# A change to a kernel

A Trainium2 kernel in raw Bass. Each change is traced through the code before it is run; then its result is given, and at the end why.

## The inputs

From the reference program:

~~~python
kernel_name = 'mk_dlrm_tower_d1_rec_r8_147a77'
~~~

The reference program's inputs, by name, type and shape:

~~~text
dense_ctx: float32 [512, 16]
ids: int32 [512, 16]
tbl_0: float32 [1250, 256]
tbl_1: float32 [1250, 256]
tbl_2: float32 [12500, 256]
tbl_3: float32 [1000, 256]
tbl_4: float32 [12500, 256]
tbl_5: float32 [1250, 256]
tbl_6: float32 [12500, 256]
tbl_7: float32 [1000, 256]
tbl_8: float32 [1250, 256]
tbl_9: float32 [1250, 256]
tbl_10: float32 [1250, 256]
tbl_11: float32 [12500, 256]
tbl_12: float32 [12500, 256]
tbl_13: float32 [1250, 256]
tbl_14: float32 [12500, 256]
tbl_15: float32 [12500, 256]
W_top1: float32 [64, 512]
b_top1: float32 [512]
W_top2: float32 [512, 256]
b_top2: float32 [256]
W_top3: float32 [256, 1]
L0_rec_Ws: float32 [3, 16, 256]
L0_rec_bs: float32 [3, 16]
~~~

## The kernel

This version passes the check below.

~~~python
from contextlib import ExitStack
import numpy as np
import concourse.bass as bass
from concourse import mybir
F32 = mybir.dt.float32
I32 = mybir.dt.int32
ACT = mybir.ActivationFunctionType
AX = mybir.AxisListType
ALU = mybir.AluOpType
B, F, E = 512, 16, 256
P = 128
GB = P // F
NT = 4
UB = NT * GB
NU = B // UB
NV = 2
NPR = 4
EH = 64
NC = E // EH
NQ = 2
HB = UB // NQ
HC = P
CB = 2
SB = NQ * CB
NJ = 4
TR = P // NJ
PAIRS = F * (F - 1) // 2
COLS = PAIRS + F
YC = CB * COLS
NS = NU + 1
H1, H2 = 512, 256
HC1, HC2 = H1 // P, H2 // P
ROWS = 96
KROWS = ROWS + F + 1
VOCAB = [1250, 1250, 12500, 1000, 12500, 1250, 12500, 1000, 1250, 1250, 1250, 12500, 12500, 1250,
         12500, 12500]
FIRST_PAIR = {8: 0, 4: 64, 2: 96, 1: 112}
ROOT_HALF = float(np.sqrt(np.float32(0.5)))
POOL_FIRST = 2
POOL_ROWS = {9: 5, 14: 5, NU - 1: 8}
STAGES = [(s, l) for s in range(NU + 1) for l in range(2) if 0 <= s - l < NU]
ACT_SHARE = {(NU - 2, 0): 2, (NU - 1, 1): 3, (NU, 1): 3, (NU - 3, 1): 0, (NU - 2, 1): 0}
FOLDS = [(NU - 3, 1), (NU - 2, 1)]
DVE_SUMS = [(NU - 2, 0), (NU - 1, 1), (NU, 1)]
ACT_SUMS = STAGES[:STAGES.index((NU - 4, 0))] + [
    (NU - 4, 0), (NU - 3, 0), (NU - 2, 0), (NU - 4, 1), (NU - 1, 0), (NU - 1, 1), (NU, 1)]
PIECES = [(NU - 2, 0), (NU - 2, 1), (NU - 1, 0), (NU - 1, 1), (NU, None)]
PIECE_BLOCKS = [(0, SB), (SB, 2 * SB), (0, CB), (CB, 2 * SB), (SB, 2 * SB)]
PC = 4
NK = NU // PC
PW = PC * UB
LAST = NK - 1
FLOW = 2
FIRST = 7
LOOP = range(3, FIRST)
TOWER_LOOP = range(FIRST, NU - 1)
def pool_rows(n):
    return POOL_ROWS.get(n, 4) if n >= POOL_FIRST else 0
def act_share(half):
    return ACT_SHARE.get(half, SB)
def build(nc, table, ids, vocab, ident, mask_g, spread, sel, w0, w1l, w2l, b0row, bias,
          w1, w2, b2, w3, b2row, w3row, dense, out):
    ctx = ExitStack()
    with ctx:
        def sb(name, shape, dt=F32):
            return ctx.enter_context(nc.sbuf_tensor(name, shape, dt))
        def pb(name, shape):
            return ctx.enter_context(nc.psum_tensor(name, shape, F32))
        def sem(name):
            return ctx.enter_context(nc.semaphore(name))
        ids_sb = sb("ids_sb", [P, B // GB], I32)
        vocab_sb = sb("vocab_sb", [P, 3])
        idf = sb("idf", [P, B // GB])
        idw = sb("idw", [P, B // GB])
        idx = sb("idx", [P, B // GB], I32)
        X = sb("X", [P, NV, NT, E])
        XT = sb("XT", [P, NV, NQ, NC, HC])
        PR = sb("PR", [P, 2, NQ, NC, GB, COLS])
        U = sb("U", [P, (NS + 2) * 2 * SB * F])
        zz = sb("zz", [P, 2, NS + 1, SB])
        z2 = sb("z2", [P, NU, SB])
        zx = sb("zx", [P, 2 * SB, F])
        prod = sb("prod", [P, NPR, 2 * SB, F, F])
        ident_sb = sb("ident_sb", [P, P])
        mask_g_sb = sb("mask_g_sb", [P, F])
        spread_sb = sb("spread_sb", [P, P])
        sel_sb = sb("sel_sb", [P, P // F, TR])
        w0_sb = sb("w0_sb", [P, NC, TR])
        w1l_sb = sb("w1l_sb", [P, NC, TR])
        w2l_sb = sb("w2l_sb", [P, NC, TR])
        b0row_sb = sb("b0row_sb", [1, TR])
        minus_half = sb("minus_half", [1, CB * F])
        bias_sb = sb("bias_sb", [P, 3])
        floor_sb = sb("floor_sb", [P, 3])
        lifted_sb = sb("lifted_sb", [P, 3])
        bias2 = sb("bias2", [P, 1])
        w1_sb = sb("w1_sb", [KROWS, H1])
        w2_sb = sb("w2_sb", [P, HC1, H2])
        b2_sb = sb("b2_sb", [P, HC2])
        w3_sb = sb("w3_sb", [P, HC2])
        H = sb("H", [KROWS, B])
        h1 = sb("h1", [P, 2, HC1, PW])
        h2 = sb("h2", [P, HC2, PW])
        b2row_sb = sb("b2row_sb", [1, H2])
        ones = sb("ones", [1, PW])
        zeros = sb("zeros", [P, P])
        w3row_sb = sb("w3row_sb", [P, H2])
        weighted = sb("weighted", [P, H2])
        y_last = sb("y_last", [PW, 1])
        y_sb = sb("y_sb", [1, B])
        rows = nc.dram_tensor("sums_rows", (NK, 3, P, PC * SB), F32, kind="Internal").ap()
        T = pb("T", [P, 2, NQ, NC, HC])
        Y = pb("Y", [P, 2, 512])
        YD = pb("YD", [P, 512])
        ZB = pb("ZB", [P, 512])
        zb = ZB[:, 0:2 * SB * F].rearrange("q (b g) -> q b g", g=F)
        mask_g_ps = ZB[:, P:P + F]
        ids_in = sem("ids_in")
        vocab_in = sem("vocab_in")
        ident_in = sem("ident_in")
        bias_in = sem("bias_in")
        spread_in = sem("spread_in")
        consts_in = sem("consts_in")
        weights_in = sem("weights_in")
        dense_in = sem("dense_in")
        index_ready = sem("index_ready")
        dve_step = sem("dve_step")
        bias2_ready = sem("bias2_ready")
        floors_ready = sem("floors_ready")
        minus_half_ready = sem("minus_half_ready")
        gathered = [[sem(f"gathered{v}{q}") for q in range(NQ)] for v in range(NV)]
        transposed = sem("transposed")
        xt_ready = sem("xt_ready")
        squared = sem("squared")
        dve_products = sem("dve_products")
        pool_products = sem("pool_products")
        u_ready = sem("u_ready")
        u_read = sem("u_read")
        y_ready = sem("y_ready")
        z0_ready = sem("z0_ready")
        mask_ready = sem("mask_ready")
        zx_ready = sem("zx_ready")
        zb_ready = sem("zb_ready")
        prod_ready = sem("prod_ready")
        act_summed = sem("act_summed")
        dve_summed = sem("dve_summed")
        pool_step = sem("pool_step")
        relu_ready = sem("relu_ready")
        folded = sem("folded")
        fold_summed = sem("fold_summed")
        zeroed = sem("zeroed")
        zeros_ready = sem("zeros_ready")
        h_in = sem("h_in")
        sums_out = [sem(f"sums_out{k}") for k in range(NK)]
        h_last_in = sem("h_last_in")
        selected = sem("selected")
        hidden1 = sem("hidden1")
        hidden2 = sem("hidden2")
        output = sem("output")
        h_ready = sem("h_ready")
        h1_ready = sem("h1_ready")
        h1_dve = sem("h1_dve")
        h2_dve = sem("h2_dve")
        last_done = sem("last_done")
        h2_ready = sem("h2_ready")
        y_done = sem("y_done")
        stored = sem("stored")
        def wait(eng, s, value):
            if not isinstance(value, int) or value > 0:
                eng.wait_ge(s, value)
        def halves_filled(n):
            return NQ * (n + 1)
        def dve_done(n, h=NQ - 1):
            if isinstance(n, int) and n <= 0:
                return 1 + h if n == 0 else 0
            return n + 2 + h + (n - NU + 2) if isinstance(n, int) and n >= NU - 2 else n + 2
        def pool_done(n, h=NQ - 1):
            return NQ * (n - POOL_FIRST) + h + 1
        def stage_blocks(s):
            return (SB if s == NU else 0), (SB if s == 0 else 2 * SB)
        def outer_done(half, part=0):
            return STAGES.index(half) + 1 + (STAGES.index(half) > STAGES.index((NU - 1, 0))) + part
        def piece(s, part=None):
            return NU - 1 + PIECES.index((s, part)) if isinstance(s, int) and s >= NU - 2 else s + 1
        def piece_blocks(s, part=None):
            return PIECE_BLOCKS[PIECES.index((s, part))] if s >= NU - 2 else stage_blocks(s)
        def wait_sums(eng, half):
            if half in ACT_SUMS:
                eng.wait_ge(act_summed, ACT_SUMS.index(half) + 1)
            if half in DVE_SUMS:
                eng.wait_ge(dve_summed, DVE_SUMS.index(half) + 1)
            if half in FOLDS:
                eng.wait_ge(fold_summed, FOLDS.index(half) + 1)
        def sum_to(half):
            s, l = half
            return zz[:, 1, s + 1, :] if l == 0 else z2[:, s - 1, :]
        def sums_of(k):
            n0, n1 = PC * k, PC * (k + 1)
            return zz[:, 0, n0:n1, :], zz[:, 1, n0 + 1:n1 + 1, :], z2[:, n0:n1, :]
        def stage_u(s):
            return U[:, s * P:(s + 1) * P].rearrange("q (b f) -> q b f", f=F)
        T_bank = [[T[:, p, q, :, :].rearrange("q c n -> q (c n)") for q in range(NQ)]
                  for p in range(2)]
        def zb_of(s, part=None):
            if isinstance(s, int) and s >= NU - 2 and part != 1:
                return T_bank[0][0][:, 0:P].rearrange("q (b g) -> q b g", g=F)
            return zb
        def u_psum(l):
            return YD[:, SB * F * l:SB * F * (l + 1)]
        def hidden1_psum(k, half):
            bank = (YD[:, P:], YD[:, P:]) if k < FLOW else (YD[:, P:], T_bank[1][1]) if k < LAST else \
                (Y[:, 1, :], YD[:, P:])
            return bank[half][:, 0:2 * PW].rearrange("q (c n) -> q c n", n=PW)
        def hidden2_psum(k, c):
            return YD[:, P + PW * c:P + PW * (c + 1)] if k < FLOW else T_bank[1][0][:, PW * c:PW * (c + 1)]
        def output_psum(k):
            return YD[0:1, 3 * P:4 * P] if k < FLOW else T_bank[0][1][0:1, P * k:P * (k + 1)]
        def selected_psum(k, l):
            bank = Y[:, 0, 0:PW] if k == LAST else T_bank[1][0][:, 2 * PW:3 * PW]
            return bank[TR * l:TR * (l + 1), :]
        last_psum = T_bank[1][1][:, 2 * PW:2 * PW + H2]
        def h1_of(k, c):
            return h1[:, 1 if k == LAST else 0, c, :]
        def columns(k):
            return slice(PW * k, PW * (k + 1)) if isinstance(k, int) else bass.ds(PW * k, PW)
        block = ctx.enter_context(nc.Block())
        @block.sync
        def _(sp):
            sp.dma_start(ids_sb[:], ids).then_inc(ids_in, 16)
            sp.dma_start(ident_sb[:], ident).then_inc(ident_in, 16)
            sp.dma_start(bias_sb[:], bias).then_inc(bias_in, 16)
            for tile, src in ((w1l_sb, w1l), (w2l_sb, w2l), (w0_sb, w0), (mask_g_sb, mask_g),
                              (b0row_sb, b0row)):
                sp.dma_start(tile[:], src).then_inc(consts_in, 16)
            sp.wait_ge(xt_ready, 1)
            sp.dma_start(spread_sb[:], spread).then_inc(spread_in, 16)
            sp.wait_ge(xt_ready, 2 * NQ)
            for tile, src in ((sel_sb, sel), (w1_sb, w1), (w2_sb, w2), (b2_sb, b2), (w3_sb, w3),
                              (b2row_sb, b2row), (w3row_sb, w3row)):
                sp.dma_start(tile[:], src).then_inc(weights_in, 16)
            sp.dma_start(H[ROWS:KROWS, :], dense).then_inc(dense_in, 16)
            sp.wait_ge(zeroed, 1)
            def to_rows(k, l, landed):
                sp.dma_start(rows[k, l].rearrange("p (n b) -> p n b", b=SB), sums_of(k)[l])\
                    .then_inc(sums_out[k], 16)
                sp.wait_ge(sums_out[k], 16 * (l + 1))
                sp.dma_start(H[TR * l:TR * l + F, PW * k:PW * (k + 1)].rearrange("q (g i) -> q g i", g=P // F),
                             rows[k, l].rearrange("(g q) i -> q g i", q=F)).then_inc(landed, 16)
            for k in range(NK):
                sp.wait_ge(z0_ready, 2 * PC * (k + 1))
                to_rows(k, 0, h_in if k < LAST else h_last_in)
                if k < LAST:
                    wait_sums(sp, (PC * (k + 1) - 1, 0))
                    to_rows(k, 1, h_in)
                if k < FLOW:
                    wait_sums(sp, (PC * (k + 1), 1))
                    to_rows(k, 2, h_in)
            sp.wait_ge(y_done, LAST)
            sp.dma_start(out, y_sb[:]).then_inc(stored, 16)
            sp.wait_ge(stored, 16)
        def multiply(eng, pr, x0, x1, rect):
            h, f0, f1 = rect
            first = FIRST_PAIR[h]
            pr = pr[:, :, first:first + F // 2 * h].rearrange("q n (k f g) -> q n k f g", f=h, g=h)
            if (f0, f1) == (0, h):
                pr = pr.rearrange("q n k f g -> q n k (f g)")
            else:
                pr = pr[:, :, 0, f0:f1, :]
            x0 = x0.rearrange("q (n f x) -> q n f x", f=2 * h, x=1)[:, :, f0:f1, :]
            x1 = x1.rearrange("q (n x g) -> q n x g", g=2 * h, x=1)[:, :, :, h:2 * h]
            shape = [P, x0.shape[1], f1 - f0, h]
            return eng.tensor_tensor(pr, x0.broadcast_to(shape), x1.broadcast_to(shape), ALU.mult)
        def views(n, qs):
            if len(qs) == NQ:
                return (PR[:, n % 2, :, :, :, :].rearrange("q h c b s -> q (h c b) s"),
                        T[:, n % 2, :, :, :].rearrange("q h c n -> q (h c n)"),
                        XT[:, n % NV, :, :, :].rearrange("q h c n -> q (h c n)"))
            h = qs[0]
            return (PR[:, n % 2, h, :, :, :].rearrange("q c b s -> q (c b) s"),
                    T[:, n % 2, h, :, :].rearrange("q c n -> q (c n)"),
                    XT[:, n % NV, h, :, :].rearrange("q c n -> q (c n)"))
        @block.gpsimd
        def _(pool):
            def gather(n):
                wait(pool, transposed, halves_filled(n - NV))
                for g in range(NT):
                    pool.indirect_dma_start(
                        out=X[:, n % NV, g, :], out_offset=None, in_=table,
                        in_offset=bass.IndirectOffsetOnAxis(
                            ap=idx[:, NT * n + g:NT * n + g + 1], axis=0),
                    ).then_inc(gathered[n % NV][g // 2], 16)
            pool.wait_ge(index_ready, 1)
            gather(0)
            pool.wait_ge(index_ready, 2)
            for n in range(1, POOL_FIRST + 2):
                gather(n)
            for n in range(POOL_FIRST, NU):
                for q in range(NQ):
                    wait(pool, y_ready, 2 * (n - 2) + q + 1)
                    pool.wait_ge(xt_ready, NQ * n + q + 1)
                    pr, _, x = views(n, [q])
                    multiply(nc.gpsimd, pr, x, x, (8, 0, pool_rows(n))).then_inc(pool_products, 1)
                    if q == 0 and n < NU - 2:
                        gather(n + 2)
            pool.wait_ge(bias_in, 16)
            step = 0
            for s, l in FOLDS:
                b0 = act_share((s, l))
                q = prod[:, s % NPR, SB * l + b0:SB * (l + 1), :, :].rearrange("q b f g -> q b (f g)")
                if (s, l) != FOLDS[0]:
                    pool.wait_ge(prod_ready, outer_done((s, l)))
                    pool.tensor_scalar(q, q, bias_sb[:, l + 1:l + 2], 0.0, ALU.add, ALU.max)\
                        .then_inc(pool_step, 1)
                    step += 1
                    pool.wait_ge(pool_step, step)
                else:
                    pool.wait_ge(relu_ready, 1)
                pool.tensor_tensor(q[:, :, 0:P], q[:, :, 0:P], q[:, :, P:2 * P], ALU.add)\
                    .then_inc(pool_step, 1)
                step += 1
                pool.wait_ge(pool_step, step)
                pool.tensor_tensor(q[:, :, 0:P // 2], q[:, :, 0:P // 2], q[:, :, P // 2:P], ALU.add)\
                    .then_inc(folded, 1)
        @block.scalar
        def _(act):
            def fill(n, qs=(0, 1)):
                act.wait_ge(transposed, NQ * n + qs[-1] + 1)
                wait(act, dve_products, dve_done(n - NV))
                wait(act, pool_products, pool_done(n - NV))
                wait(act, u_ready, n - NV + 1)
                _, t, x = views(n, qs)
                act.activation(x, t, ACT.Copy).then_inc(xt_ready, len(qs))
            def square(n):
                wait(act, y_ready, 2 * (n - 1))
                act.wait_ge(xt_ready, halves_filled(n))
                pr, _, x = views(n, (0, 1))
                act.activation(pr[:, :, PAIRS:COLS], x.rearrange("q (n f) -> q n f", f=F), ACT.Square,
                               scale=ROOT_HALF).then_inc(squared, 1)
            def read_u(n, l=None):
                at = n * P
                act.wait_ge(u_ready, n + 1 + (l or 0))
                if l is not None:
                    at += 3 * SB * F * l
                    act.activation(U[:, at:at + SB * F], u_psum(l), ACT.Copy).then_inc(u_read, 1)
                    return
                act.activation(U[:, at:at + 3 * P].rearrange("q (k w) -> q k w", k=2)[:, :, 0:SB * F],
                               YD[:, 0:P].rearrange("q (k w) -> q k w", k=2), ACT.Copy)\
                    .then_inc(u_read, 1)
            def sum_y(n, h):
                act.wait_ge(y_ready, 2 * n + h + 1)
                for b in range(CB):
                    y = Y[:, h, b * COLS:(b + 1) * COLS]
                    k = CB * h + b
                    last = act.activation(y, y, ACT.Relu, bias=bias2[:], scale=2.0,
                                          accum_out=zz[:, 0, n, k:k + 1])
                last.then_inc(z0_ready, 1)
            def sum_prod(half, part=None):
                s, l = half
                mine = range(act_share(half))
                act.wait_ge(prod_ready, outer_done(half))
                for b in part or mine:
                    if half == (NU - 1, 0) and b >= CB:
                        act.wait_ge(prod_ready, outer_done(half, 1))
                    q = prod[:, s % NPR, SB * l + b, :, :]
                    last = act.activation(q, q, ACT.Relu, bias=bias_sb[:, l + 1:l + 2],
                                          accum_out=sum_to(half)[:, b:b + 1])
                if b == mine[-1]:
                    last.then_inc(act_summed, 1)
            def relu_prod(half):
                s, l = half
                act.wait_ge(prod_ready, outer_done(half))
                q = prod[:, s % NPR, SB * l + act_share(half):SB * (l + 1), :, :]
                act.activation(q, q, ACT.Relu, bias=bias_sb[:, l + 1:l + 2]).then_inc(relu_ready, 1)
            def read_hidden1(k, half):
                act.wait_ge(hidden1, 2 * k + half + 1)
                act.activation(h1[:, 1 if k == LAST else 0, 2 * half:2 * half + 2, :], hidden1_psum(k, half),
                               ACT.Relu).then_inc(h1_ready, 1)
            def read_hidden2(k, c):
                act.wait_ge(hidden2, 2 * k + c + 1)
                act.activation(h2[:, c, :], hidden2_psum(k, c), ACT.Relu, bias=b2_sb[:, c:c + 1])\
                    .then_inc(h2_ready, 1)
            def read_selected(k, l):
                act.wait_ge(selected, 1 + (l if k == LAST else 0))
                act.activation(H[TR * l:TR * (l + 1), columns(k)], selected_psum(k, l), ACT.Copy)\
                    .then_inc(h_ready, 1)
            def read_output(k):
                act.wait_ge(output, k + 1)
                act.activation(y_sb[:, columns(k)], output_psum(k), ACT.Copy).then_inc(y_done, 1)
            def read_between(n):
                k, part = (n - FIRST) // PC, (n - FIRST) % PC
                if 0 <= k < FLOW and part in (1, 2):
                    (read_hidden1(k, 1) if part == 1 else read_hidden2(k, 1))
            def read_behind(n):
                k, part = (n - FIRST) // PC, (n - FIRST) % PC
                if 0 <= k < FLOW and part < 3:
                    act.wait_ge(u_ready, n + 1)
                    (read_hidden1(k, 0) if part == 0 else read_hidden2(k, 0) if part == 1 else read_output(k))
            act.dma_start(vocab_sb[:], vocab).then_inc(vocab_in, 16)
            fill(0, (0,))
            fill(0, (1,))
            act.wait_ge(bias_in, 16)
            act.wait_ge(bias2_ready, 1)
            for n in range(NU - 1):
                if n >= 1:
                    read_behind(n - 1)
                    read_u(n - 1)
                if n == FIRST:
                    act.wait_ge(weights_in, 16 * 7)
                if n >= 1:
                    sum_y(n - 1, 0)
                if n >= 2:
                    fill(n + 1)
                read_between(n)
                square(n)
                if n == 0:
                    fill(1, (0,))
                    fill(1, (1,))
                if n >= 1:
                    sum_y(n - 1, 1)
                if n == 1:
                    fill(2)
                for half in STAGES:
                    if half[0] == n - 2 and half != (NU - 4, 1):
                        sum_prod(half)
            read_u(NU - 2)
            sum_prod((NU - 4, 1), [0])
            square(NU - 1)
            sum_y(NU - 2, 0)
            sum_prod((NU - 4, 1), [1])
            sum_prod((NU - 3, 0), [0])
            sum_y(NU - 2, 1)
            read_u(NU - 1, 0)
            sum_prod((NU - 3, 0), [1, 2, 3])
            sum_prod((NU - 4, 1), [2])
            sum_y(NU - 1, 0)
            relu_prod((NU - 3, 1))
            sum_prod((NU - 2, 0))
            sum_prod((NU - 4, 1), [3])
            sum_y(NU - 1, 1)
            read_u(NU - 1, 1)
            read_selected(LAST - 1, 2)
            sum_prod((NU - 1, 0))
            read_hidden1(LAST - 1, 0)
            read_hidden1(LAST - 1, 1)
            sum_prod((NU - 1, 1))
            sum_prod((NU, 1))
            read_selected(LAST, 1)
            read_selected(LAST, 2)
            for c in range(2):
                act.wait_ge(hidden1, 2 * LAST + 1)
                act.activation(h1_of(LAST, c), hidden1_psum(LAST, 0)[:, c, :], ACT.Relu).then_inc(h1_ready, 1)
            act.wait_ge(output, LAST + 1)
            act.activation(y_sb[:, PW * (LAST - 1):B], T_bank[0][1][0:1, P * (LAST - 1):P * (LAST + 1)], ACT.Copy)\
                .then_inc(y_done, 1)
        @block.vector
        def _(dve):
            chain = [0]
            def link(ins):
                chain[0] += 1
                ins.then_inc(dve_step, 1)
                dve.wait_ge(dve_step, chain[0])
            dve.memset(zeros[:], 0.0).then_inc(zeros_ready, 1)
            dve.wait_ge(ids_in, 16)
            dve.wait_ge(vocab_in, 16)
            for cols in (slice(0, NT), slice(NT, B // GB)):
                link(dve.tensor_scalar(idw[:, cols], ids_sb[:, cols], 0.0, vocab_sb[:, 0:1], ALU.is_lt,
                                       ALU.mult))
                link(dve.scalar_tensor_tensor(out=idf[:, cols], in0=idw[:, cols],
                                              scalar=vocab_sb[:, 1:2], in1=ids_sb[:, cols],
                                              op0=ALU.add, op1=ALU.add))
                dve.tensor_scalar(idx[:, cols], idf[:, cols], vocab_sb[:, 1:2], vocab_sb[:, 2:3],
                                  ALU.max, ALU.min).then_inc(index_ready, 1)
            dve.memset(minus_half[:], -0.5).then_inc(minus_half_ready, 1)
            dve.memset(ones[:], 1.0).then_inc(minus_half_ready, 1)
            dve.memset(H[0:ROWS, :], 0.0).then_inc(zeroed, 1)
            link(dve.memset(zz[:, 1, 0, :], 0.0))
            dve.wait_ge(bias_in, 16)
            dve.tensor_scalar(bias2[:], bias_sb[:, 0:1], 2.0, None, ALU.mult)\
                .then_inc(bias2_ready, 1)
            dve.tensor_scalar(floor_sb[:], bias_sb[:], -1.0, None, ALU.mult).then_inc(floors_ready, 1)
            dve.tensor_scalar(lifted_sb[:], bias_sb[:], float(F * F), None, ALU.mult)\
                .then_inc(floors_ready, 1)
            dve.wait_ge(floors_ready, 2)
            def spread_z(s, part=None):
                b0, b1 = piece_blocks(s, part)
                if s < NU and b0 < SB:
                    dve.wait_ge(z0_ready, 2 * s + (1 if b1 == CB else 2))
                if s >= 1 and b1 > SB:
                    wait_sums(dve, (s - 1, 0))
                wait(dve, zb_ready, s if part is None and s < NU else
                     max(piece(*p) for p, (c0, c1) in zip([(NU - 3, None)] + PIECES, [(0, 2 * SB)] + PIECE_BLOCKS)
                         if c0 < b1 and b0 < c1 and piece(*p) < piece(s, part)))
                mask = mask_g_sb[:] if (s, part) == (NU - 1, 0) else mask_g_ps
                if (b0, b1) == (0, 2 * SB):
                    shape = [P, 2, SB, F]
                    last = dve.tensor_tensor(
                        zx.rearrange("q (l b) g -> q l b g", l=2),
                        zz[:, :, s, :].rearrange("q l (b x) -> q l b x", x=1).broadcast_to(shape),
                        mask.rearrange("q (x y g) -> q x y g", x=1, y=1).broadcast_to(shape), ALU.mult)
                else:
                    for l in range(2):
                        c0, c1 = max(b0, SB * l), min(b1, SB * (l + 1))
                        if c0 < c1:
                            last = dve.tensor_tensor(
                                zx[:, c0:c1, :],
                                zz[:, l, s, c0 - SB * l:c1 - SB * l].rearrange("q (b x) -> q b x", x=1)
                                .broadcast_to([P, c1 - c0, F]),
                                mask.rearrange("q (x g) -> q x g", x=1).broadcast_to([P, c1 - c0, F]),
                                ALU.mult)
                last.then_inc(zx_ready, 1)
            def outer(s, ls, part=None):
                for half in STAGES:
                    if half[0] == s - NPR:
                        wait_sums(dve, half)
                dve.wait_ge(zb_ready, piece(s, part))
                dve.wait_ge(u_read, s + 1)
                b0, b1 = SB * ls[0], SB * (ls[-1] + 1)
                if s == NU - 1 and ls == [0]:
                    b0, b1 = CB * part, CB * (part + 1)
                nb = b1 - b0
                dve.tensor_tensor(
                    prod[:, s % NPR, b0:b1, :, :],
                    stage_u(s)[:, b0:b1, :].rearrange("q b (f x) -> q b f x", x=1)
                    .broadcast_to([P, nb, F, F]),
                    zb_of(s, part)[:, b0:b1, :].rearrange("q b (x g) -> q b x g", x=1)
                    .broadcast_to([P, nb, F, F]), ALU.mult).then_inc(prod_ready, len(ls))
            def sum_prod(half):
                s, l = half
                dve.wait_ge(prod_ready, outer_done(half))
                for b in range(act_share(half), SB):
                    q = prod[:, s % NPR, SB * l + b, :, :].rearrange("q f g -> q (f g)")
                    last = dve.tensor_scalar(q, q, floor_sb[:, l + 1:l + 2], lifted_sb[:, l + 1:l + 2],
                                             ALU.max, ALU.add, accum_out=sum_to(half)[:, b:b + 1])
                last.then_inc(dve_summed, 1)
            def sum_fold(half):
                s, l = half
                b0 = act_share(half)
                dve.wait_ge(folded, FOLDS.index(half) + 1)
                q = prod[:, s % NPR, SB * l + b0:SB * (l + 1), :, :].rearrange("q b f g -> q b (f g)")
                dve.tensor_reduce(sum_to(half)[:, b0:SB], q[:, :, 0:P // 2], axis=AX.X, op=ALU.add)\
                    .then_inc(fold_summed, 1)
            def products(n, qs, rect):
                pr, t, x = views(n, qs)
                return multiply(nc.vector, pr, t, x, rect)
            for n in range(NU):
                wait(dve, y_ready, 2 * (n - 1))
                left = [(8, pool_rows(n), 8)] if pool_rows(n) < 8 else []
                if n == 0:
                    for q in range(NQ):
                        dve.wait_ge(xt_ready, q + 1)
                        for rect in [(4, 0, 4)] + left + [(2, 0, 2), (1, 0, 1)]:
                            last = products(n, [q], rect)
                        last.then_inc(dve_products, 1)
                elif n < NU - 2:
                    if n == 2:
                        dve.wait_ge(mask_ready, 1)
                        spread_z(0)
                    dve.wait_ge(xt_ready, halves_filled(n))
                    for rect in left:
                        products(n, [0, 1], rect)
                    if n > 2:
                        spread_z(n - 2)
                    products(n, [0, 1], (4, 0, 4))
                    if n >= 2:
                        outer(n - 2, [0] if n == 2 else [0, 1])
                    products(n, [0, 1], (2, 0, 2))
                    products(n, [0, 1], (1, 0, 1)).then_inc(dve_products, 1)
                elif n == NU - 2:
                    dve.wait_ge(xt_ready, halves_filled(n))
                    for rect in left + [(4, 0, 4)]:
                        products(n, [0], rect)
                    spread_z(n - 2)
                    products(n, [0], (2, 0, 2))
                    products(n, [0], (1, 0, 1)).then_inc(dve_products, 1)
                    for rect in left + [(4, 0, 4)]:
                        products(n, [1], rect)
                    outer(n - 2, [0, 1])
                    products(n, [1], (2, 0, 2))
                    products(n, [1], (1, 0, 1)).then_inc(dve_products, 1)
                else:
                    dve.wait_ge(xt_ready, halves_filled(n))
                    for rect in left + [(4, 0, 4), (2, 0, 2)]:
                        products(n, [0], rect)
                    spread_z(n - 2)
                    products(n, [0], (1, 0, 1)).then_inc(dve_products, 1)
                    for rect in left + [(4, 0, 4)]:
                        products(n, [1], rect)
                    outer(n - 2, [0])
                    outer(n - 2, [1])
                    products(n, [1], (2, 0, 2))
                    spread_z(n - 1, 0)
                    products(n, [1], (1, 0, 1)).then_inc(dve_products, 1)
            outer(NU - 2, [0], 0)
            spread_z(NU - 2, 1)
            spread_z(NU - 1, 0)
            outer(NU - 2, [1], 1)
            sum_prod((NU - 2, 0))
            outer(NU - 1, [0], 0)
            spread_z(NU - 1, 1)
            outer(NU - 1, [0], 1)
            outer(NU - 1, [1], 1)
            spread_z(NU)
            sum_fold((NU - 3, 1))
            outer(NU, [1])
            sum_prod((NU - 1, 1))
            sum_prod((NU, 1))
            sum_fold((NU - 2, 1))
            dve.wait_ge(weights_in, 16 * 7)
            dve.wait_ge(hidden2, 2 * LAST)
            for c in range(HC2):
                dve.tensor_scalar(h2[:, c, :], hidden2_psum(LAST - 1, c), b2_sb[:, c:c + 1], 0.0, ALU.add,
                                  ALU.max).then_inc(h2_dve, 1)
            dve.wait_ge(hidden1, 2 * LAST + 2)
            for c in range(2):
                dve.tensor_scalar(h1_of(LAST, 2 + c), hidden1_psum(LAST, 1)[:, c, :], 0.0, None, ALU.max)\
                    .then_inc(h1_dve, 1)
            dve.wait_ge(hidden2, 2 * LAST + 1)
            dve.scalar_tensor_tensor(out=weighted[:], in0=last_psum, scalar=0.0, in1=w3row_sb[:], op0=ALU.max,
                                     op1=ALU.mult, accum_out=y_last[:]).then_inc(last_done, 1)
        @block.tensor
        def _(pe):
            def transpose(n, v, r, hs=(0, 1)):
                wait(pe, xt_ready, halves_filled(n - 2))
                wait(pe, dve_products, dve_done(n - 2))
                for h in hs:
                    pe.wait_ge(gathered[v][h], 32 * r + 32)
                    for c in range(NC):
                        last = pe.transpose(
                            T[:, v, h, c, :],
                            X[:, v, 2 * h:2 * h + 2, :].rearrange("q g (e c) -> q c (g e)", c=NC)
                            [:, c, :], ident_sb[:])
                    last.then_inc(transposed, 1)
            def layer_u(n, v, ls=(0, 1)):
                pe.wait_ge(xt_ready, halves_filled(n))
                wait(pe, u_read, n + ls[0])
                for l in ls:
                    for c in range(NC):
                        for j in range(NJ):
                            last = pe.matmul(
                                u_psum(l)[TR * j:TR * j + TR, :], (w1l_sb, w2l_sb)[l][:, c, :],
                                XT[:, v, :, c, CB * F * j:CB * F * (j + 1)],
                                start=c == 0, stop=c == NC - 1)
                last.then_inc(u_ready, 1)
            def contract(n, v, h, spreads=()):
                pe.wait_ge(dve_products, dve_done(n, h))
                wait(pe, pool_products, pool_done(n, h))
                pe.wait_ge(squared, n + 1)
                wait(pe, z0_ready, 2 * (n - 1) + h + 1)
                for c in range(NC):
                    if c >= NC - len(spreads):
                        spread_rows(*spreads[c - NC])
                    for j in range(NJ):
                        pe.matmul(
                            Y[TR * j:TR * j + TR, h, 0:YC], w0_sb[:, c, :],
                            PR[:, v, h, c, CB * j:CB * (j + 1), :].rearrange("q b s -> q (b s)"),
                            start=c == 0, stop=False)
                for j in range(NJ):
                    out_d = Y[TR * j:TR * j + TR, h, 0:YC].rearrange("q (b s) -> q b s", b=CB)
                    last = pe.matmul(out_d[:, :, PAIRS:COLS], b0row_sb[:],
                                     minus_half[:].rearrange("q (b f) -> q b f", b=CB),
                                     start=False, stop=True)
                last.then_inc(y_ready, 1)
            def spread_rows(s, part=None):
                b0, b1 = piece_blocks(s, part) if isinstance(s, int) else (0, 2 * SB)
                pe.wait_ge(zx_ready, piece(s, part))
                if not isinstance(s, int):
                    pe.wait_ge(prod_ready, 2 * s - 1)
                elif s == NU:
                    pe.wait_ge(prod_ready, outer_done((NU - 1, 0), 0))
                elif s == NU - 1:
                    pe.wait_ge(prod_ready, outer_done((s - 1, part)))
                elif s >= 1 and part != 0:
                    pe.wait_ge(prod_ready, outer_done((s - 1, min(s - 1, 1))))
                pe.matmul(zb_of(s, part)[:, b0:b1, :], spread_sb[:], zx[:, b0:b1, :], start=True, stop=True)\
                    .then_inc(zb_ready, 1)
            def select(k, l):
                for half in STAGES:
                    if half[1] == l - 1 and PC * k <= half[0] - half[1] < PC * (k + 1):
                        wait_sums(pe, half)
                to = selected_psum(k, l).rearrange("q (g n b) -> q g n b", n=PC, b=SB)
                for g in range(P // F):
                    last = pe.matmul(to[:, g, :, :], sel_sb[:, g, :], sums_of(k)[l], start=True, stop=True)
                last.then_inc(selected, 1)
            def first_hidden(k, half):
                w = k if isinstance(k, int) else 0
                for c in range(2):
                    at = (2 * half + c) * P
                    last = pe.matmul(hidden1_psum(w, half)[:, c, :], w1_sb[:, at:at + P], H[:, columns(k)],
                                     start=True, stop=True)
                last.then_inc(hidden1, 1)
            def second_hidden(k, c):
                w = k if isinstance(k, int) else 0
                for q in range(HC1):
                    last = pe.matmul(hidden2_psum(w, c), w2_sb[:, q, c * P:(c + 1) * P], h1_of(w, q),
                                     start=q == 0, stop=q == HC1 - 1)
                last.then_inc(hidden2, 1)
            def outputs(k):
                w = k if isinstance(k, int) else 0
                for q in range(HC2):
                    last = pe.matmul(output_psum(w), w3_sb[:, q:q + 1], h2[:, q, :], start=q == 0,
                                     stop=q == HC2 - 1)
                last.then_inc(output, 1)
            def keep_busy(to, count):
                for _ in range(count):
                    pe.matmul(to, ident_sb[:], ident_sb[:], start=True, stop=True)
            pe.wait_ge(zeros_ready, 1)
            for _ in range(20):
                pe.matmul(ZB[:, 2 * P:3 * P], zeros[:], zeros[:], start=True, stop=True)
            pe.wait_ge(ident_in, 16)
            def step(n, v, r, k=None, part=None):
                contract(n - 1, 1 - v, 0)
                if isinstance(n, int) and n == 2:
                    pe.wait_ge(spread_in, 16)
                spread_rows(n - 2)
                transpose(n + 1, 1 - v, r + v)
                if part == 1:
                    pe.wait_ge(u_read, n)
                    pe.wait_ge(h1_ready, 2 * k + 1)
                    first_hidden(k, 1)
                elif part == 2:
                    pe.wait_ge(u_read, n)
                    pe.wait_ge(h2_ready, 2 * k + 1)
                    second_hidden(k, 1)
                contract(n - 1, 1 - v, 1)
                if part == 0:
                    pe.wait_ge(weights_in, 16 * 7)
                    pe.wait_ge(dense_in, 16)
                    pe.wait_ge(h_in, 16 * 3 * (k + 1))
                    pe.wait_ge(u_read, n)
                    first_hidden(k, 0)
                elif part == 1:
                    pe.wait_ge(h1_ready, 2 * k + 2)
                    second_hidden(k, 0)
                elif part == 2:
                    pe.wait_ge(h2_ready, 2 * k + 2)
                    outputs(k)
                layer_u(n, v)
            transpose(0, 0, 0)
            keep_busy(ZB[:, 2 * P:3 * P], 8)
            pe.wait_ge(consts_in, 16 * 5)
            pe.wait_ge(minus_half_ready, 1)
            pe.matmul(mask_g_ps, ident_sb[:], mask_g_sb[:], start=True, stop=True).then_inc(mask_ready, 1)
            transpose(1, 1, 0)
            contract(0, 0, 0)
            layer_u(0, 0)
            contract(0, 0, 1)
            transpose(2, 0, 1)
            layer_u(1, 1)
            pe.wait_ge(z0_ready, 2)
            keep_busy(Y[:, 1, 0:P], 7)
            for n in range(2, LOOP[0]):
                step(n, n % NV, n // NV)
            with nc.tensor.Fori(1, len(LOOP) // NV + 1) as i:
                step(NV * i + 1, 1, i)
                step(NV * i + 2, 0, i + 1)
            with nc.tensor.Fori(0, len(TOWER_LOOP) // PC) as i:
                for part in range(PC):
                    n = FIRST + part
                    step(PC * i + n, n % NV, PC // NV * i + n // NV, i, part)
            last = (NU - 1) % NV
            contract(NU - 2, 1 - last, 0)
            layer_u(NU - 1, last, (0,))
            spread_rows(NU - 3)
            contract(NU - 2, 1 - last, 1)
            contract(NU - 1, last, 0, [(NU - 2, 0)])
            contract(NU - 1, last, 1, [(NU - 2, 1), (NU - 1, 0)])
            layer_u(NU - 1, last, (1,))
            select(LAST - 1, 2)
            spread_rows(NU - 1, 1)
            pe.wait_ge(h_in, 16 * (3 * LAST - 1))
            pe.wait_ge(h_ready, 1)
            pe.wait_ge(y_done, LAST - 1)
            pe.wait_ge(u_read, NU + 1)
            for half in range(2):
                first_hidden(LAST - 1, half)
            keep_busy(T_bank[1][0][:, 0:P], 5)
            spread_rows(NU)
            pe.wait_ge(h1_ready, 2 * LAST)
            second_hidden(LAST - 1, 0)
            second_hidden(LAST - 1, 1)
            pe.wait_ge(minus_half_ready, 2)
            pe.matmul(last_psum, ones[:], b2row_sb[:], start=True, stop=False)
            select(LAST, 1)
            keep_busy(Y[:, 1, 0:P], 2)
            select(LAST, 2)
            pe.wait_ge(h2_dve, HC2)
            outputs(LAST - 1)
            pe.wait_ge(h_last_in, 16)
            pe.wait_ge(h_ready, 3)
            for half in range(2):
                first_hidden(LAST, half)
            for q in range(HC1):
                if q < 2:
                    pe.wait_ge(h1_ready, 2 * LAST + 1 + q)
                else:
                    pe.wait_ge(h1_dve, q - 1)
                tile = pe.matmul(last_psum, h1_of(LAST, q), w2_sb[:, q, :], start=False, stop=q == HC1 - 1)
            tile.then_inc(hidden2, 1)
            pe.wait_ge(last_done, 1)
            pe.matmul(output_psum(LAST), y_last[:], ident_sb[:], start=True, stop=True).then_inc(output, 1)
def layout(inputs):
    f32 = np.float32
    a = {k: np.asarray(v) for k, v in inputs.items()}
    p = np.arange(P)
    first = np.concatenate([[0], np.cumsum(VOCAB)[:-1]])
    vocab = np.stack([np.tile(v, GB) for v in (np.array(VOCAB), first, first + np.array(VOCAB) - 1)],
                     axis=1).astype(f32)
    def stationary(l):
        w = np.zeros((2, EH, NC, 2, F), f32)
        for h in range(2):
            w[h, :, :, h, :] = a["L0_rec_Ws"][l].T.reshape(EH, NC, F)
        return w.reshape(P, NC, TR)
    group = p // F
    sel = np.zeros((P, P // F, TR), f32)
    sel[p, group, p % F] = 1
    bs = a["L0_rec_bs"]
    w1 = np.zeros((KROWS, H1), f32)
    for l in range(3):
        w1[TR * l:TR * l + F] = a["W_top1"][F * l:F * l + F]
    w1[ROWS:ROWS + F] = a["W_top1"][3 * F:]
    w1[ROWS + F] = a["b_top1"]
    slot = np.arange(B).reshape(NK, P // F, PC, NQ, CB)
    slot = slot.reshape(NK, NJ, 2, PC, NQ, CB).transpose(0, 3, 4, 2, 1, 5).reshape(B)
    return {
        "table": np.concatenate([a[f"tbl_{f}"] for f in range(F)], axis=0),
        "ids": a["ids"][slot].reshape(B // GB, P).T, "vocab": vocab,
        "ident": np.eye(P, dtype=f32),
        "mask_g": (p[:, None] % F == np.arange(F)).astype(f32),
        "spread": (group[:, None] == group[None, :]).astype(f32),
        "sel": sel,
        "w0": stationary(0), "w1l": stationary(1), "w2l": stationary(2),
        "b0row": np.tile(bs[0], 2)[None, :],
        "bias": np.stack([np.tile(b, P // F) for b in bs], axis=1),
        "w1": w1,
        "w2": a["W_top2"].reshape(H1 // P, P, H2).transpose(1, 0, 2),
        "b2": a["b_top2"].reshape(H2 // P, P).T,
        "w3": a["W_top3"].reshape(H2 // P, P).T,
        "b2row": a["b_top2"][None, :], "w3row": np.tile(a["W_top3"].T, (P, 1)),
        "dense": np.concatenate([a["dense_ctx"].T, np.ones((1, B), f32)]),
    }
def kernel(**inputs):
    import concourse.bacc as bacc
    from concourse.bass_utils import run_bass_kernel_spmd
    nc = bacc.Bacc("TRN2", target_bir_lowering=False, num_devices=1)
    arrays, args = {}, {}
    for name, v in layout(inputs).items():
        v = np.ascontiguousarray(v)
        arrays[f"in_{name}"] = v
        args[name] = nc.dram_tensor(f"in_{name}", v.shape, mybir.dt.from_np(v.dtype),
                                    kind="ExternalInput").ap()
    out = nc.dram_tensor("out_0", (1, B), F32, kind="ExternalOutput").ap()
    build(nc, out=out, **args)
    r = run_bass_kernel_spmd(nc, [arrays], core_ids=[0])
    return r.results[0]["out_0"].reshape(B, 1)
~~~

## The check

Each version is built for the chip and then run in the instruction-level simulator with its race detector on. The run must end, and the outputs must be finite and agree with the reference within bounds. A version can fail by a data race, a semaphore race, a deadlock, NaN or inf, wrong values, a read of memory that it has not written, or a refusal by the build. The simulator fills memory that was never written with NaN and refuses most reads of bytes that still belong to an earlier tile. The race detector takes semaphore waits and drains, with what follows from them, as order. Queue order serves between TensorE's matmuls and transposes, except in the row-tile case below; on another engine it does not order a compute instruction's write after an earlier compute instruction's read, whatever the distance. It also counts as data races, when nothing orders them, two engines on one PSUM bank and 32-partition quadrant, reads included; two matmuls from different row tiles of one tiling mode into one bank and quadrant; and two Pool instructions in which different Q7 cores both read or both write the same 16 partitions, the cores being counted from each operand's start partition. A wait on an engine's compute instruction covers its earlier compute instructions. Most reads of SBUF or PSUM bytes last written under another tensor's name are refused, padding included.

## Change 1, to the kernel above

~~~diff
--- before.py
+++ after.py
@@ -51,9 +51,8 @@
 PW = PC * UB
 LAST = NK - 1
 FLOW = 2
-FIRST = 7
-LOOP = range(3, FIRST)
-TOWER_LOOP = range(FIRST, NU - 1)
+FIRST = 8
+LOOP = range(3, 7)
 def pool_rows(n):
     return POOL_ROWS.get(n, 4) if n >= POOL_FIRST else 0
 def act_share(half):
@@ -386,15 +385,13 @@
             def read_output(k):
                 act.wait_ge(output, k + 1)
                 act.activation(y_sb[:, columns(k)], output_psum(k), ACT.Copy).then_inc(y_done, 1)
-            def read_between(n):
+            def read_tower(n):
                 k, part = (n - FIRST) // PC, (n - FIRST) % PC
-                if 0 <= k < FLOW and part in (1, 2):
-                    (read_hidden1(k, 1) if part == 1 else read_hidden2(k, 1))
-            def read_behind(n):
-                k, part = (n - FIRST) // PC, (n - FIRST) % PC
-                if 0 <= k < FLOW and part < 3:
-                    act.wait_ge(u_ready, n + 1)
-                    (read_hidden1(k, 0) if part == 0 else read_hidden2(k, 0) if part == 1 else read_output(k))
+                if k < 0:
+                    return
+                (read_hidden1(k, part) if part < 2 else read_hidden2(k, part - 2))
+                if part == 0 and k >= 1:
+                    read_output(k - 1)
             act.dma_start(vocab_sb[:], vocab).then_inc(vocab_in, 16)
             fill(0, (0,))
             fill(0, (1,))
@@ -402,7 +399,6 @@
             act.wait_ge(bias2_ready, 1)
             for n in range(NU - 1):
                 if n >= 1:
-                    read_behind(n - 1)
                     read_u(n - 1)
                 if n == FIRST:
                     act.wait_ge(weights_in, 16 * 7)
@@ -410,7 +406,7 @@
                     sum_y(n - 1, 0)
                 if n >= 2:
                     fill(n + 1)
-                read_between(n)
+                read_tower(n)
                 square(n)
                 if n == 0:
                     fill(1, (0,))
@@ -438,10 +434,12 @@
             sum_prod((NU - 4, 1), [3])
             sum_y(NU - 1, 1)
             read_u(NU - 1, 1)
+            read_hidden2(FLOW - 1, 1)
             read_selected(LAST - 1, 2)
             sum_prod((NU - 1, 0))
             read_hidden1(LAST - 1, 0)
             read_hidden1(LAST - 1, 1)
+            read_output(FLOW - 1)
             sum_prod((NU - 1, 1))
             sum_prod((NU, 1))
             read_selected(LAST, 1)
@@ -607,6 +605,7 @@
             sum_fold((NU - 2, 1))
             dve.wait_ge(weights_in, 16 * 7)
             dve.wait_ge(hidden2, 2 * LAST)
+            dve.wait_ge(output, FLOW)
             for c in range(HC2):
                 dve.tensor_scalar(h2[:, c, :], hidden2_psum(LAST - 1, c), b2_sb[:, c:c + 1], 0.0, ALU.add,
                                   ALU.max).then_inc(h2_dve, 1)
@@ -630,18 +629,25 @@
                             X[:, v, 2 * h:2 * h + 2, :].rearrange("q g (e c) -> q c (g e)", c=NC)
                             [:, c, :], ident_sb[:])
                     last.then_inc(transposed, 1)
-            def layer_u(n, v, ls=(0, 1)):
-                pe.wait_ge(xt_ready, halves_filled(n))
-                wait(pe, u_read, n + ls[0])
-                for l in ls:
-                    for c in range(NC):
+            def layer_u(n, v, parts=range(4)):
+                if parts[0] == 0:
+                    pe.wait_ge(xt_ready, halves_filled(n))
+                    wait(pe, u_read, n)
+                    if isinstance(n, int) and FIRST <= n < NU - 1:
+                        k, part = (n - FIRST) // PC, (n - FIRST) % PC
+                        wait(pe, y_done, k if part == 0 else 0)
+                        pe.wait_ge(*((h1_ready, 2 * k + part + 1) if part < 2 else (h2_ready, 2 * k + part - 1)))
+                for part in parts:
+                    l = part // 2
+                    for c in (0, 1) if part % 2 == 0 else (2, 3):
                         for j in range(NJ):
                             last = pe.matmul(
                                 u_psum(l)[TR * j:TR * j + TR, :], (w1l_sb, w2l_sb)[l][:, c, :],
                                 XT[:, v, :, c, CB * F * j:CB * F * (j + 1)],
                                 start=c == 0, stop=c == NC - 1)
-                last.then_inc(u_ready, 1)
-            def contract(n, v, h, spreads=()):
+                if parts[-1] == 3 or len(parts) == 2:
+                    last.then_inc(u_ready, 1)
+            def contract(n, v, h, spreads=(), beside=None):
                 pe.wait_ge(dve_products, dve_done(n, h))
                 wait(pe, pool_products, pool_done(n, h))
                 pe.wait_ge(squared, n + 1)
@@ -654,12 +660,16 @@
                             Y[TR * j:TR * j + TR, h, 0:YC], w0_sb[:, c, :],
                             PR[:, v, h, c, CB * j:CB * (j + 1), :].rearrange("q b s -> q (b s)"),
                             start=c == 0, stop=False)
+                    if beside is not None and c < NC - 1:
+                        layer_u(*beside, (c,))
                 for j in range(NJ):
                     out_d = Y[TR * j:TR * j + TR, h, 0:YC].rearrange("q (b s) -> q b s", b=CB)
                     last = pe.matmul(out_d[:, :, PAIRS:COLS], b0row_sb[:],
                                      minus_half[:].rearrange("q (b f) -> q b f", b=CB),
                                      start=False, stop=True)
                 last.then_inc(y_ready, 1)
+                if beside is not None:
+                    layer_u(*beside, (NC - 1,))
             def spread_rows(s, part=None):
                 b0, b1 = piece_blocks(s, part) if isinstance(s, int) else (0, 2 * SB)
                 pe.wait_ge(zx_ready, piece(s, part))
@@ -707,34 +717,31 @@
             for _ in range(20):
                 pe.matmul(ZB[:, 2 * P:3 * P], zeros[:], zeros[:], start=True, stop=True)
             pe.wait_ge(ident_in, 16)
-            def step(n, v, r, k=None, part=None):
+            def step(n, v, r):
                 contract(n - 1, 1 - v, 0)
                 if isinstance(n, int) and n == 2:
                     pe.wait_ge(spread_in, 16)
                 spread_rows(n - 2)
                 transpose(n + 1, 1 - v, r + v)
-                if part == 1:
-                    pe.wait_ge(u_read, n)
-                    pe.wait_ge(h1_ready, 2 * k + 1)
-                    first_hidden(k, 1)
-                elif part == 2:
-                    pe.wait_ge(u_read, n)
-                    pe.wait_ge(h2_ready, 2 * k + 1)
-                    second_hidden(k, 1)
-                contract(n - 1, 1 - v, 1)
+                if isinstance(n, int):
+                    tower_part(n)
+                contract(n - 1, 1 - v, 1, beside=(n, v))
+            def tower_part(n):
+                k, part = (n - FIRST) // PC, (n - FIRST) % PC
+                if k < 0:
+                    return
+                pe.wait_ge(u_read, n)
                 if part == 0:
+                    if k >= 1:
+                        outputs(k - 1)
                     pe.wait_ge(weights_in, 16 * 7)
                     pe.wait_ge(dense_in, 16)
                     pe.wait_ge(h_in, 16 * 3 * (k + 1))
-                    pe.wait_ge(u_read, n)
                     first_hidden(k, 0)
                 elif part == 1:
-                    pe.wait_ge(h1_ready, 2 * k + 2)
-                    second_hidden(k, 0)
-                elif part == 2:
-                    pe.wait_ge(h2_ready, 2 * k + 2)
-                    outputs(k)
-                layer_u(n, v)
+                    first_hidden(k, 1)
+                else:
+                    second_hidden(k, part - 2)
             transpose(0, 0, 0)
             keep_busy(ZB[:, 2 * P:3 * P], 8)
             pe.wait_ge(consts_in, 16 * 5)
@@ -753,27 +760,26 @@
             with nc.tensor.Fori(1, len(LOOP) // NV + 1) as i:
                 step(NV * i + 1, 1, i)
                 step(NV * i + 2, 0, i + 1)
-            with nc.tensor.Fori(0, len(TOWER_LOOP) // PC) as i:
-                for part in range(PC):
-                    n = FIRST + part
-                    step(PC * i + n, n % NV, PC // NV * i + n // NV, i, part)
+            for n in range(LOOP[-1] + 1, NU - 1):
+                step(n, n % NV, n // NV)
             last = (NU - 1) % NV
             contract(NU - 2, 1 - last, 0)
-            layer_u(NU - 1, last, (0,))
+            layer_u(NU - 1, last, (0, 1))
             spread_rows(NU - 3)
             contract(NU - 2, 1 - last, 1)
             contract(NU - 1, last, 0, [(NU - 2, 0)])
             contract(NU - 1, last, 1, [(NU - 2, 1), (NU - 1, 0)])
-            layer_u(NU - 1, last, (1,))
+            second_hidden(FLOW - 1, 1)
+            layer_u(NU - 1, last, (2, 3))
             select(LAST - 1, 2)
             spread_rows(NU - 1, 1)
             pe.wait_ge(h_in, 16 * (3 * LAST - 1))
             pe.wait_ge(h_ready, 1)
-            pe.wait_ge(y_done, LAST - 1)
             pe.wait_ge(u_read, NU + 1)
+            pe.wait_ge(h2_ready, 2 * FLOW)
+            outputs(FLOW - 1)
             for half in range(2):
                 first_hidden(LAST - 1, half)
-            keep_busy(T_bank[1][0][:, 0:P], 5)
             spread_rows(NU)
             pe.wait_ge(h1_ready, 2 * LAST)
             second_hidden(LAST - 1, 0)
@@ -786,6 +792,7 @@
             pe.wait_ge(h2_dve, HC2)
             outputs(LAST - 1)
             pe.wait_ge(h_last_in, 16)
+            pe.wait_ge(y_done, FLOW)
             pe.wait_ge(h_ready, 3)
             for half in range(2):
                 first_hidden(LAST, half)
~~~

### Trace

1. The diff, in order.
- Constants: `FIRST` 7 to 8, `LOOP = range(3, 7)`, `TOWER_LOOP` removed.
- ACT: `read_tower` replaces `read_between` and `read_behind`. The tail gains `read_hidden2(FLOW - 1, 1)` and `read_output(FLOW - 1)`.
- DVE: an added wait on `output`.
- PE `layer_u`: four parts, new waits on `y_done`, `h1_ready` and `h2_ready`. `contract` gets `beside`.
- PE `step`/`tower_part`: tower work sits before `contract(n-1, 1)`, unrolled for 7..14.
- PE tail: `second_hidden(1,1)` and `outputs(1)` added, `keep_busy` removed, the `y_done` wait moved.

2. Sizes: NU=16, NK=4, LAST=3. Bank YD holds u in columns 0:128, hidden1 in 128:384, hidden2 in 128:256 and 256:384, and output in 384:512 of partition 0. Steps are n=2, then Fori 3..6, then 7..14. `step(n, n % NV, n // NV)` gives n=7: v=1, r=3, the same as `NV*i+1, 1, i`. At int n=14, `spread_rows(12)` waits `prod_ready` for `outer_done((11,1))` = 22+1 = 23, equal to 2*12-1. The removed Fori loses no count.

3. Tower schedule. n=8..11 is k=0, parts 0..3. n=12,13,14 is k=1, parts 0,1,2. Part 3 of k=1 is the tail's `second_hidden(1,1)`. n=7 gives k=-1 and both functions return. Counts: hidden1 1,2,3,4; hidden2 1,2,3 then 4; output 1 at n=12, 2 in the tail. `read_tower` waits for exactly those values.

4. Could ACT read YD while PE writes it? At n=8, `tower_part` waits `u_read` 8, so `read_u(7)` is done, as is everything ACT did earlier. ACT's `read_hidden1(0,0)` waits `hidden1` 1. The next PE write to YD is part 0 of `layer_u(8)`, which waits `h1_ready` 1. Values at n=9..14: h1_ready 2, h2_ready 1, h2_ready 2, then y_done 1 with h1_ready 3, h1_ready 4, h2_ready 3. At n=12 both `outputs(0)` and `first_hidden(1,0)` precede the hidden1 increment that ACT awaits first, and y_done 1 covers `read_output(0)`. The collision rule by bank and quadrant is met.

5. Could the interleave damage an accumulation? `layer_u` parts 0,1 are l=0 with c 0..3, and parts 2,3 are l=1. Contract accumulates in Y[:,1], a different bank. The Trainium skill's PSUM page confines a first-matmul clear to its own bank and quadrants. No tower matmul falls between parts 0..3 inside a step. In the tail, `(0, 1)` completes l=0 before `second_hidden(1,1)`, and `(2, 3)` starts l=1 anew. Each form increments `u_ready` once: by `parts[-1] == 3`, or by length 2.

6. Deadlock inside `contract(n-1, 1, beside)`? Before `y_ready` reaches 2n, PE needs u_read n and h1_ready or h2_ready. ACT's iteration n runs `read_u(n-1)` (u_ready n, earlier step), `sum_y(n-1,0)` (y_ready 2n-1, already issued), `fill(n+1)` (transpose earlier in this step, DVE and Pool work of n-1), and `read_tower(n)` (tower_part already issued). `sum_y(n-1,1)`, the one needing y_ready 2n, follows. DVE iteration n-1 needs y_ready 2(n-2), `spread_rows(n-3)`, u_read n-2, and fills and sums made in earlier ACT iterations. No cycle.

7. Is `h_in` now ambiguous? The wait for 48 moved from step 7 to step 8. SP's k=1 copies start after `z0_ready` 16, made by `sum_y(7,1)`, which needs `contract(7,1)`. In step 8 that contract comes after `tower_part(8)`, so no fourth increment can help meet 48. Likewise 96 is awaited at step 12, while k=2 needs z0_ready 24 from `contract(11,1)`, later in that same step. k=0 needs sums of (4,1), made in ACT iteration 6; k=1 needs (8,1), made in iteration 10. Closed on order and on progress.

8. h1 and h2 reuse. `second_hidden(0,0)` at n=10 reads all h1 after h1_ready 2 was awaited at n=9. `outputs(0)` at n=12 reads h2 after h2_ready 2 was awaited in layer_u(11). `read_hidden1(1,0)` overwrites h1 after hidden1 3, which follows `second_hidden(0,1)`. `read_hidden2(1,0)` overwrites h2[:,0] after hidden2 3, which follows `outputs(0)`.

9. Tail: the old `layer_u(NU - 1, last, (1,))` waited `u_read` 16, while `(2, 3)` waits nothing, and `second_hidden(1,1)` also writes YD. Can `read_u(NU - 1, 0)` still be reading YD? `contract(15,1)` only waits z0_ready 30, from `sum_y(14,1)`, which ACT issues just before that read, so this alone does not cover it. However its spreads include `(NU - 1, 0)`, which waits `zx_ready` piece = 15+2 = 17. DVE's seventeenth spread is `spread_z(NU - 1, 0)`, with blocks (0, CB), and it waits `z0_ready` 2*15+1 = 31. That increment is `sum_y(15,0)`, after `read_u(NU-1,0)` on ACT, and a wait on a compute instruction covers earlier compute ones. The read is ordered before both writers.

10. Tail continued. ACT's `read_hidden2(1,1)` follows `read_u(NU-1,1)`, which waits u_ready 17, the end of `(2, 3)`; no PE write to YD remains until `u_read` 17 and `h2_ready` 4. Then `outputs(1)` and `first_hidden(2,0)` write YD, and ACT awaits hidden1 5, covering both. Half 1 goes to T_bank[1][1]. `read_output(1)` follows; the next YD write is `first_hidden(3,1)`, after `y_done` 2. Between them PE writes T banks and Y only.

11. Tail h1/h2 and progress. `second_hidden(1,1)` has h1_ready 4 from layer_u(13). DVE writes h2 after hidden2 6 and output 2, both past `outputs(1)`. ACT's `read_selected(2,2)` needs `select`, which depends on (12,1) sums, already finished on ACT. `sum_prod((15,0))` needs `spread_rows(NU-1,1)`, issued before PE's `h_in` wait. Final counts: output 4 and y_done 3 match `LAST + 1` and SP's `LAST`. y_sb columns 0:128, 128:256 and 256:512 are each written once.

12. Forecast: no fault found. The riskiest access is the tail's write to YD without the old `u_read` 16 wait; `dve.wait_ge(z0_ready, 2 * s + (1 if b1 == CB else 2))`, passed on through `zx_ready` 17, closes it. The new operands are matmuls and ACT PSUM reads of kinds legal for their engines. A pass is expected.

Verdict before the run: it passes the check (chance of passing: 89 in 100).

### Result

The version passed the check.

## Why change 1 passed

A near version failed with a data race:

~~~text
PsumBankConflict: PSUM bank conflict (core 0): Activation READ(YD) and the earlier PE WRITE(YD) both use PSUM bank 6, partitions 0-31, and nothing orders them: the earlier instruction is PE instruction #1019 and engine Activation is only synchronized with PE instructions through #1017.
Prior Instruction I-2266 :  PE Matmult out=[dt.float32@YD_set+256:[[512, 128], [1, 128]]] in=[dt.float32@H_set+128:[[512, 113], [1, 128]], dt.float32@w1_sb_set+128:[[512, 113], [1, 128]]] start_tensor_calc=True stop_tensor_calc=True tile_size=(128, 128) tile_position=(0, 0)  update:S[hidden1]++1
[cut]
~~~

From that version to this one:

~~~diff
--- before.py
+++ after.py
@@ -390,7 +390,7 @@
                 if k < 0:
                     return
+                (read_hidden1(k, part) if part < 2 else read_hidden2(k, part - 2))
                 if part == 0 and k >= 1:
                     read_output(k - 1)
-                (read_hidden1(k, part) if part < 2 else read_hidden2(k, part - 2))
             act.dma_start(vocab_sb[:], vocab).then_inc(vocab_in, 16)
             fill(0, (0,))
~~~

The tightest place is n = 12. There `tower_part` issues `outputs(k - 1)` and then `first_hidden(k, 0)` with no wait between them that holds for ACT's output read. Both write YD: output 0 at columns 384:512 of partition 0, hidden1 at columns 128:384. The message puts YD in bank 6, so both meet on partitions 0-31.

In this version ACT runs `read_hidden1(1, 0)` first, which waits for `hidden1` 3. The last matmul of `first_hidden(1, 0)` posts that increment, and by the check's rule a wait on an engine's compute instruction covers its earlier compute ones. When `read_output(0)` starts, both hidden1 matmuls are finished. The next YD write, part 0 of `layer_u(12)`, is held by `wait(pe, y_done, k if part == 0 else 0)`.

The near version called `read_output(k - 1)` first, with only `output` 1 awaited. Its message fits: the unordered PE #1019 writes `YD_set+256` from `w1_sb_set+128` and `H_set+128` and updates `hidden1`, which is the second matmul of `first_hidden(1, 0)`. ACT was synchronized only through #1017, likely the last matmul of `outputs(0)`.

The deciding rule is bank and quadrant, not address. The check and the message state it, and the Trainium skill's PSUM page reports such pairs as a hardware error, reads included.

The trace in hindsight. Step 4 decided it: "both `outputs(0)` and `first_hidden(1,0)` precede the hidden1 increment that ACT awaits first". That is the order whose reversal raced in the near version. Recounting gives the same values for n = 8 to 14 (h1_ready 1, 2; h2_ready 1, 2; y_done 1 with h1_ready 3; h1_ready 4; h2_ready 3), and for the tail z0_ready 31, zx_ready 17, u_read 17, output 4 and y_done 3. The pass settles, for the simulator, the doubt of step 9 about the dropped `u_read` 16 wait and that of step 6 about progress. Step 12 ranked the tail write as riskiest; the near failure lay at the `read_output` of step 4.

To carry over. When two matmul groups go to one PSUM bank and quadrant back to back, check that the reader first waits on the later group's semaphore, even if its own columns come from the earlier group. Check this whenever calls that wait and read are reordered.
